# A change to a kernel

A Trainium2 kernel in raw Bass. Each change is traced through the code before it is run; then its result is given, and at the end why.

## The inputs

From the reference program:

~~~python
kernel_name = 'mk_xattn_seq_d2_seqx_r2_630cf9'
~~~

The reference program's inputs, by name, type and shape:

~~~text
x: float32 [32, 224, 512]
ctx_512: float32 [32, 750, 256]
L0_xattn_Wq: float32 [512, 512]
L0_xattn_bq: float32 [512]
L0_xattn_Wk: float32 [256, 512]
L0_xattn_bk: float32 [512]
L0_xattn_Wv: float32 [256, 512]
L0_xattn_bv: float32 [512]
L0_xattn_gamma: float32 [512]
L0_xattn_beta: float32 [512]
L1_xattn_Wq: float32 [512, 512]
L1_xattn_bq: float32 [512]
L1_xattn_Wk: float32 [256, 512]
L1_xattn_bk: float32 [512]
L1_xattn_Wv: float32 [256, 512]
L1_xattn_bv: float32 [512]
L1_xattn_gamma: float32 [512]
L1_xattn_beta: float32 [512]
~~~

## The kernel

This version passes the check below. Parts that the changes do not touch are left out, as marked.

~~~python
from contextlib import ExitStack
import concourse.bass as bass
from concourse import mybir
ALU = mybir.AluOpType
ACT = mybir.ActivationFunctionType
F32 = mybir.dt.float32
F32R = mybir.dt.float32r
LAYERS = 2
EPS = 1e-6
LOOP_TURNS = 2
LOOP_UNITS = 2 * LOOP_TURNS
R_HALF = 1
# ... lines 13 to 15 left out
def make_schedule(batches):
# ... lines 17 to 21 left out
    class Unit:
# ... lines 23 to 32 left out
        def first(self):
# ... lines 34 to 37 left out
        def n(self, d=0, m=1, add=0):
            if self.j is None:
                return m * count(self.u + d) + add
            return self.j * (LOOP_UNITS * m) + (m * (self.u + d) + add)
# ... lines 42 to 56 left out
def build_xattn(nc, x, ctx, weights, out):
    B, T, E = x.shape
    _, M, L = ctx.shape
    P = 128
    TP, TH = T // 2, 2
    MC = 6
    MP = M // MC
    EC, LC = E // P, L // P
    HALF = MC // 2
# ... lines 66 to 72 left out
    with ExitStack() as stack:
# ... lines 74 to 77 left out
        def sem(name):
            return stack.enter_context(nc.semaphore(name))
# ... lines 80 to 83 left out
        c_col = sb("c_col", [P, LAYERS, LC + 1])
# ... lines 85 to 90 left out
        bk_col = sb("bk_col", [P, LAYERS, EC])
        bq_sum = sb("bq_sum", [P, EC])
        bq_row = sb("bq_row", [P, E])
        bk_row = sb("bk_row", [P, E])
        ident = sb("ident", [P, P])
        ones = sb("ones", [P, 2])
# ... lines 97 to 100 left out
        raw = sb("raw", [P, 2, MC, L])
# ... lines 102 to 118 left out
        probs = sb("probs", [P, 4, MC, T])
        psum3 = sb("psum3", [P, HALF, T])
        psum_all = sb("psum_all", [P, T])
        oT_hi = sb("oT_hi", [P, LC, T], F32R)
        oT_lo = sb("oT_lo", [P, LC, T], F32R)
        y = sb("y", [P, 2, TH, E])
        z = sb("z", [P, LAYERS, TH, E])
        bn = sb("bn", [P, 2, TH, 6])
        mv = sb("mv", [P, 2, TH, 2])
        ve = sb("ve", [P, 2, TH])
        rstd = sb("rstd", [P, 2, TH])
        nmr = sb("nmr", [P, 2, TH])
        Wq_raw = [y[:, :, :, :].rearrange("p a h e -> p (a h) e"), Wq_next[:, :, :]]
        WqT = y_out[:, :, :, :].rearrange("p a h e -> p (a h) e")
        Wk_raw = [x1[:, 0, :, :], Wk_next[:, :, :]]
        Wv_raw = [x1[:, 1, :, :], Wv_next[:, :, :]]
        WkT = probs[:, 1, :, :].rearrange("p c t -> p (c t)")[:, 0:EC * (L + 1)].rearrange("p (f l) -> p f l", f=EC)
        score_bank = [bank("score_bank0"), bank("score_bank1")]
        t_bank = [bank("t_bank0"), bank("t_bank1")]
        oq_bank = [bank("oq_bank0"), bank("oq_bank1")]
        pv_bank = [bank("pv_bank0"), bank("pv_bank1")]
        r_psum = oq_bank[R_HALF][0:TP, T:T + TH]
# ... lines 141 to 143 left out
        k_loaded = [sem("k_loaded0"), sem("k_loaded1")]
        v_loaded = [sem("v_loaded0"), sem("v_loaded1")]
        b_loaded = [sem("b_loaded0"), sem("b_loaded1")]
        rows_loaded = [sem("rows_loaded0"), sem("rows_loaded1")]
        bv_loaded = sem("bv_loaded")
        wT_ready = sem("wT_ready")
# ... lines 150 to 162 stand in the diff
        x_loaded = [sem("x_loaded0"), sem("x_loaded1")]
        xb_loaded = sem("xb_loaded")
        cb_loaded = sem("cb_loaded")
        raw_loaded = [[sem("raw_loaded00"), sem("raw_loaded01")], [sem("raw_loaded10"), sem("raw_loaded11")]]
# ... lines 167 to 175 left out
        dot_done = sem("dot_done")
# ... lines 177 to 182 left out
        smax_done = sem("smax_done")
        exp_done = sem("exp_done")
        rsum_done = sem("rsum_done")
        probs_done = sem("probs_done")
        psum3_done = sem("psum3_done")
        psum1_done = sem("psum1_done")
        psum_done = sem("psum_done")
        o_ready = sem("o_ready")
# ... lines 191 to 212 left out
        def turns(eng, turn, first=FIRST):
# ... lines 214 to 234 left out
        def is_last(u):
            return u.j is None and u.u == LAST
# ... lines 237 to 240 left out
        fold_bank = [score_bank + pv_bank, [score_bank[1], score_bank[0]] + pv_bank]
# ... lines 242 to 244 left out
        a0, a1, a2, b0 = Unit(0), Unit(2), Unit(4), Unit(3)
# ... lines 246 to 252 left out
        def _(sp):
            def load_q(l):
                W = weights[l]
                Wq = W["Wq"].rearrange("(c p) f -> p c f", p=P)
                for half in range(2):
                    cols = slice(half * E // 2, (half + 1) * E // 2)
                    sp.dma_start(Wq_raw[l][:, :, cols], Wq[:, :, cols]).then_inc(q_loaded[l][half], 16)
            def load_k(l):
                W = weights[l]
                sp.dma_start(Wk_raw[l], W["Wk"].rearrange("(c p) f -> p c f", p=P)).then_inc(k_loaded[l], 16)
            def load_v(l):
                sp.dma_start(Wv_raw[l], weights[l]["Wv"].rearrange("(c p) e -> p c e", p=P)).then_inc(v_loaded[l], 16)
            def load_rows(l):
                W = weights[l]
                sp.dma_start(bv_row[:, l, :], W["bv"].partition_broadcast(P)).then_inc(rows_loaded[l], 16)
                sp.dma_start(gamma_row[:, l, :], W["gamma"].partition_broadcast(P)).then_inc(rows_loaded[l], 16)
                sp.dma_start(beta_row[:, l, :], W["beta"].partition_broadcast(P)).then_inc(rows_loaded[l], 16)
            def load_x(u):
# ... lines 271 to 275 left out
                sp.dma_start(x0[0:TP, u.slot], x[u.batch()].rearrange("(h p) e -> p h e", h=TH)).then_inc(x_loaded[u.slot], 16)
# ... lines 277 to 298 left out
            def load_ctx(u, l):
                if not u.real:
                    return
                if u.past(-4):
                    sp.wait_ge(o_ready, u.n(-1, 2, l - 1))
# ... lines 304 to 306 left out
                sp.dma_start(raw[0:MP, u.slot, :, cols], src[:, :, cols]).then_inc(raw_loaded[u.slot][l], 16)
# ... lines 308 to 320 left out
            def load_first_ctx():
                src = ctx[0].rearrange("(c p) l -> p c l", c=MC)
                for half in range(2):
                    of = slice(half * HALF, (half + 1) * HALF)
                    sp.dma_start(raw[0:MP, 0, of, :], src[:, of, :]).then_inc(raw_loaded[0][half], 16)
# ... lines 326 to 355 left out
        def _(pe):
            def transpose_weights(l, part):
                b = weight_bank[l][part]
                if part in (0, EC // 2):
                    pe.wait_ge(q_loaded[l][part // (EC // 2)], 16)
                elif part == EC:
                    pe.wait_ge(k_loaded[l], 16)
                if l == 0 and part >= EC:
                    pe.wait_ge(WqT_done, part - EC + 1)
                elif l and part == 0:
                    pe.wait_ge(w_done, 1)
                elif l and part < EC:
                    pe.wait_ge(smax_done, (0, 0, 4, 6)[part])
                elif l and part == EC:
                    pe.wait_ge(d_done, 1)
                if part < EC:
                    for e in range(EC):
                        ins = nc.tensor.transpose(b[:, e * P:(e + 1) * P], Wq_raw[l][:, e, part * P:(part + 1) * P], ident[:, :])
                else:
                    for f in range(2):
                        for c in range(LC):
                            at = f * L + c * P
                            ff = 2 * (part - EC) + f
                            ins = nc.tensor.transpose(b[:, at:at + P], Wk_raw[l][:, c, ff * P:(ff + 1) * P], ident[:, :])
                ins.then_inc(wT_ready, 1)
            def fold_weights(l, e):
                if e == 0:
                    pe.wait_ge(WqT_done, EC * (l + 1))
                    pe.wait_ge(WkT_done, 3 * (l + 1))
                    if l:
                        pe.wait_ge(bq_done, EC)
                if l and e >= 2:
                    pe.wait_ge(y_done, e - 1)
                b = fold_bank[l][e]
                for f in range(EC):
# ... lines 391 to 409 stand in the diff
                for e in range(EC):
                    ins = nc.tensor.transpose(b[:, e * P:(e + 1) * P], w_col[:, e:e + 1].to_broadcast([P, P]), ident[:, :])
                ins.then_inc(w_ready, 1)
            def transpose_first_x():
                pe.wait_ge(x_loaded[0], 16)
                for g in range(2):
                    for e in range(2):
                        for h in range(TH):
                            ee = 2 * g + e
                            ins = nc.tensor.transpose(first_x(g)[:, e, h * TP:(h + 1) * TP], x0[0:TP, 0, h, ee * P:(ee + 1) * P],
                                                      ident[0:TP, 0:TP])
                    ins.then_inc(x_turned, 1)
            def transpose_first_ctx(p):
# ... lines 423 to 426 left out
                for l in range(LC):
                    for c in range(2):
                        ins = nc.tensor.transpose(first_ctx(p)[:, l, c * MP:(c + 1) * MP], raw[0:MP, 0, 2 * p + c, l * P:(l + 1) * P],
                                                  ident[0:MP, 0:MP])
                ins.then_inc(ctx_turned, first_pieces[p])
            def transpose_x(u, g):
# ... lines 433 to 441 left out
                for e in range(2):
                    for h in range(TH):
                        at = e * T + h * TP
                        ee = 2 * g + e
                        ins = nc.tensor.transpose(b[:, at:at + TP], x_in(u, h)[:, ee * P:(ee + 1) * P],
                                                  ident[0:TP, 0:TP])
                ins.then_inc(xT_ready, 1)
            def spread_d(u):
                if not u.real:
                    return
                pe.wait_ge(dot_done, u.n(m=2))
# ... lines 453 to 459 left out
                for h in range(TH):
                    ins = nc.tensor.transpose(b[:, h * TP:(h + 1) * TP], d_col[0:TP, h:h + 1].to_broadcast([TP, P]),
                                              ident[0:TP, 0:TP])
                ins.then_inc(d_ready, 1)
            def q_product(u, l):
                if not u.real:
                    return
                if u.first and l == 0:
                    pe.wait_ge(A_lo_done, EC * (u.layer + 1))
                if u.first and u.layer == 0:
                    pe.wait_ge(ctxT_lo_done, PIECES_OF_PAIR[l])
                if u.past(-2):
                    pe.wait_ge(oT_lo_done, u.n(-2, 2, l - 1))
                    if l == R_HALF:
                        pe.wait_ge(resid_done, u.n(-2, 2))
                o = oq_bank[l][:, 0:T]
                for e in range(EC):
                    if l == 0 and e % 2 == 0:
                        pe.wait_ge(xT_hi_done, u.n(m=2, add=e // 2 - 1))
                    nc.tensor.matmul(o, A_hi[:, u.layer, e, l * P:(l + 1) * P], xT_hi[:, u.par, e, :], start=(e == 0), stop=False)
                    nc.tensor.matmul(o, A_lo[:, u.layer, e, l * P:(l + 1) * P], xT_hi[:, u.par, e, :], start=False, stop=False)
                for e in range(EC):
                    if l == 0 and e % 2 == 0:
                        pe.wait_ge(xT_lo_done, u.n(m=2, add=e // 2 - 1))
                    ins = nc.tensor.matmul(o, A_hi[:, u.layer, e, l * P:(l + 1) * P], xT_lo[:, u.par, e, :],
                                           start=False, stop=(e == EC - 1))
                ins.then_inc(q_ready, 1)
            def score_product(u, p):
# ... lines 488 to 492 left out
                if u.past(-1) or p == 2:
                    pe.wait_ge(smax_done, u.n(m=6, add=2 * p - 8))
                b = score_bank[(u.pair0() + p) % 2]
                for c in range(2):
# ... lines 497 to 503 left out
                    for l in range(LC):
                        if p == 0 and c == 0:
                            pe.wait_ge(qT_lo_done, u.n(m=2, add=l - 1))
                        ins = nc.tensor.matmul(o, cT_hi[:, u.slot, l, cols], qT_lo[:, l, :], start=False, stop=(l == LC - 1))
                ins.then_inc(s_ready, 1)
            def o_product(u, l):
                if not u.real or is_last(u):
                    return
                cols = slice(l * P, (l + 1) * P)
                if u.layer == 0:
                    pe.wait_ge(raw_loaded[u.slot][l], u.turns(16))
                if u.at(1).real:
                    pe.wait_ge(qT_lo_done, u.n(1, 2, l - 1))
                elif u.past(-1):
                    pe.wait_ge(resid_done, u.n(-1, 2))
                o = oq_bank[l][:, 0:T]
                for c in range(MC):
                    if l == 0 and c % HALF == 0:
                        pe.wait_ge(probs_done, u.n(m=2, add=c // HALF - 1))
                    ins = nc.tensor.matmul(o, raw[0:MP, u.slot, c, cols], probs[0:MP, u.par4, c, :],
                                           start=(c == 0), stop=(c == MC - 1))
                if l == R_HALF:
                    pe.wait_ge(psum_done, u.n())
                    for h in range(TH):
                        ins = nc.tensor.matmul(r_psum[:, h:h + 1], psum_all[0:MP, h * TP:(h + 1) * TP], ones[0:MP, 0:1],
                                               start=True, stop=True)
                ins.then_inc(o_ready, 1)
            def pv_product(u, h, at_end=False):
# ... lines 532 to 537 left out
                if u.first and u.layer == 0:
                    pe.wait_ge(bq_done, h + 1)
# ... lines 540 to 546 left out
                for l in range(LC):
                    if h == 0:
                        pe.wait_ge(oT_lo_done, u.n(m=2, add=l - 1))
                    ins = nc.tensor.matmul(o, oT_lo[:, l, rows], Wv_hi[:, u.layer, l, :], start=False, stop=(l == LC - 1))
                ins.then_inc(pv_ready, 1)
            def last_o_product(u):
                pe.wait_ge(resid_done, u.n(-1, 2))
                for c in range(MC):
                    pe.wait_ge(last_probs_done, c + 1)
                    for l in range(LC):
                        ins = nc.tensor.matmul(oq_bank[l][:, 0:T], raw[0:MP, u.slot, c, l * P:(l + 1) * P], probs[0:MP, u.par4, c, :],
                                               start=(c == 0), stop=(c == MC - 1))
                        if c == MC - 1:
                            ins.then_inc(o_ready, 1)
                pe.wait_ge(psum_done, u.n())
                for h in range(TH):
                    ins = nc.tensor.matmul(last_r[:, h:h + 1], psum_all[0:MP, h * TP:(h + 1) * TP], ones[0:MP, 0:1],
                                           start=True, stop=True)
                ins.then_inc(last_r_ready, 1)
            def opening():
                pe.wait_ge(consts_ready, 4)
                for part in range(6):
                    transpose_weights(0, part)
                fold_weights(0, 0)
                transpose_first_x()
# ... lines 572 to 579 stand in the diff
                q_product(a0, 1)
                score_product(a0, 0)
# ... lines 582 to 603 stand in the diff
                score_product(a1, 2)
                transpose_x(b0, 1)
                q_product(b0, 0)
                q_product(b0, 1)
                o_product(a1, 0)
# ... lines 609 to 611 left out
                o_product(a1, 1)
                score_product(b0, 2)
                q_product(a2, 0)
# ... lines 615 to 618 left out
                q_product(a2, 1)
                o_product(b0, 0)
            opening()
            def turn(i, j):
                a, b = units(i, j)
                score_product(a(+0), 0)
                o_product(b(-1), 1)
# ... lines 626 to 630 left out
                q_product(b(+0), 0)
# ... lines 632 to 637 left out
                o_product(a(+0), 1)
                score_product(b(+0), 2)
                q_product(a(+1), 0)
# ... lines 641 to 643 left out
                q_product(a(+1), 1)
                o_product(b(+0), 0)
# ... lines 646 to 650 left out
        def _(act):
            for l in range(LAYERS):
                W = weights[l]
                act.dma_start(bq_col[:, l, :], W["bq"].rearrange("(c p) -> p c", p=P),
                              allow_slow_non_contiguous=True).then_inc(b_loaded[l], 16)
                act.dma_start(bk_col[:, l, :], W["bk"].rearrange("(c p) -> p c", p=P),
                              allow_slow_non_contiguous=True).then_inc(b_loaded[l], 16)
            def load_rows(first):
                W = weights[0]
                if first == 0:
                    act.dma_start(bq_row[:, :], W["bq"].partition_broadcast(P)).then_inc(bqk_rows_loaded, 16)
                    act.dma_start(bk_row[:, :], W["bk"].partition_broadcast(P)).then_inc(bqk_rows_loaded, 16)
                elif first == 1:
                    act.dma_start(gamma_row[:, 0, :], W["gamma"].partition_broadcast(P)).then_inc(rows_loaded[0], 16)
# ... lines 665 to 670 stand in the diff
                act.wait_ge(b_loaded[l], 16 * 2)
                act.activation(WkT[:, :, L:L + 1], bk_col[:, l, :].unsqueeze(2), ACT.Identity).then_inc(WkT_done, 1)
                for g in range(2):
                    b = weight_bank[l][EC + g]
                    act.wait_ge(wT_ready, 6 * l + EC + g + 1)
                    act.activation(WkT[:, 2 * g:2 * g + 2, 0:L], b[:, :].rearrange("p (f l) -> p f l", f=2),
                                   ACT.Identity).then_inc(WkT_done, 1)
            def A_hi_part(l, e):
                act.wait_ge(A_ready, EC * l + e + 1)
                act.activation(A_hi[:, l, e, :], fold_bank[l][e][:, 0:L], ACT.Identity).then_inc(A_hi_done, 1)
            def Wv_hi_part(l):
                act.wait_ge(v_loaded[l], 16)
                act.activation(Wv_hi[:, l, :, :], Wv_raw[l], ACT.Identity).then_inc(Wv_hi_done, 1)
# ... lines 684 to 686 left out
            def ctxT_hi(u, g):
                if u.layer or not u.real:
                    return
                act.wait_ge(ctx_turned, u.batch(PIECES, g + 1))
                if u.j is not None or u.batch0 >= 2:
                    act.wait_ge(s_ready, u.n(-1, 3, PAIRS_OF_PIECE[g] - 3))
                cols = piece(g)
                act.activation(cT_hi[:, u.slot, :, cols], turned_ctx(g)[:, :, 0:cols.stop - cols.start],
                               ACT.Identity).then_inc(ctxT_hi_done, 1)
            def xT_hi_part(u, g):
                if not u.real:
                    return
                if u.layer:
                    act.wait_ge(xT_ready, u.batch(2, g + 1))
                    src = t_bank[0][:, 0:2 * T].rearrange("p (e t) -> p e t", e=2)
                else:
                    act.wait_ge(x_turned, u.batch(2, g + 1))
                    src = first_x(g) if u.first else turned_x(g)
# ... lines 705 to 707 left out
            def d_out(u):
# ... lines 709 to 711 left out
                if u.past(-1):
                    act.wait_ge(smax_done, u.n(-1, 6))
                act.activation(d_row[:, :], t_bank[0][:, 0:T], ACT.Identity).then_inc(d_done, 1)
            def q_hi(u, l):
                if not u.real:
                    return
                act.wait_ge(q_ready, u.n(m=2, add=l - 1))
# ... lines 719 to 725 stand in the diff
                if not u.real or is_last(u):
                    return
                act.wait_ge(smax_done, u.n(m=6, add=HALF * (half + 1) - 6))
                for c in range(HALF * half, HALF * (half + 1)):
                    ins = act.activation(probs[0:MP, u.par4, c, :], probs[0:MP, u.par4, c, :], ACT.Exp,
                                         bias=neg_max[0:MP, u.par4, c:c + 1], scale=-1.0, accum_out=ssum[0:MP, u.par4, c:c + 1])
                ins.then_inc(exp_done, 1)
            def last_exp(u, c):
                act.wait_ge(smax_done, u.n(m=6, add=c + 1 - 6))
                act.activation(probs[0:MP, u.par4, c, :], probs[0:MP, u.par4, c, :], ACT.Exp,
                               bias=neg_max[0:MP, u.par4, c:c + 1], scale=-1.0,
                               accum_out=ssum[0:MP, u.par4, c:c + 1]).then_inc(last_exp_done, 1)
            def normalise(u, half):
                if not u.real or is_last(u):
                    return
                act.wait_ge(rsum_done, u.n(m=2, add=half - 1))
                for c in range(HALF * half, HALF * (half + 1)):
                    ins = act.activation(probs[0:MP, u.par4, c, :], probs[0:MP, u.par4, c, :], ACT.Identity,
                                         scale=rsum[0:MP, u.par4, c:c + 1])
                ins.then_inc(probs_done, 1)
            def o_hi(u, l, at_end=False):
                if not u.real or is_last(u) != at_end:
                    return
                act.wait_ge(o_ready, u.n(m=2, add=l - 1))
                if u.past(-1) and l == 0:
                    act.wait_ge(pv_ready, u.n(-1, 2))
                act.activation(oT_hi[:, l, :], oq_bank[l][:, 0:T], ACT.Identity).then_inc(oT_hi_done, 1)
            def standardise(u, h, at_end=False):
# ... lines 754 to 756 left out
                if u.past(-2):
                    act.wait_ge(zg_done, u.n(-2, 2, h - 1))
                    if u.layer == 0:
                        act.wait_ge(xT_ready, u.batch(2))
                        act.wait_ge(dot_done, u.n(1, 2))
                act.activation(z[0:TP, u.layer, h, :], y[0:TP, u.par, h, :], ACT.Identity, bias=nmr[0:TP, u.par, h:h + 1],
                               scale=rstd[0:TP, u.par, h:h + 1]).then_inc(z_done, 1)
            def turn(i, j):
# ... lines 765 to 770 left out
                ctxT_hi(a(-1), 3)
# ... lines 772 to 778 left out
                normalise(a(-1), 0)
                normalise(a(-1), 1)
                q_hi(b(-1), 1)
                if j is None and i == 2:
                    Wv_hi_part(1)
# ... lines 784 to 790 left out
                ctxT_hi(a(+0), 0)
                q_hi(a(+0), 0)
                normalise(b(-1), 0)
                exps(b(-1), 1)
                normalise(b(-1), 1)
                q_hi(a(+0), 1)
# ... lines 797 to 837 stand in the diff
            standardise(unit_in_front, 0, True)
            standardise(unit_in_front, 1, True)
            o_hi(last_unit, 0, True)
            o_hi(last_unit, 1, True)
        @block.vector
        def _(dve):
            def WqT_out(l, part):
                if l and part == 0:
                    dve.wait_ge(w_ready, l)
                    dve.wait_ge(rows_loaded[0], 16 * 2)
                    dve.wait_ge(b_loaded[1], 16 * 2)
                dve.wait_ge(wT_ready, 6 * l + part + 1)
                b = weight_bank[l][part]
                if l:
                    dve.tensor_tensor(WqT[:, part, :], b[:, :], gamma_row[:, 0, :], ALU.mult).then_inc(WqT_done, 1)
                else:
                    dve.tensor_copy(WqT[:, part, :], b[:, :]).then_inc(WqT_done, 1)
            def sum_beta(part):
                if part:
                    dve.wait_ge(bq_done, part)
# ... lines 858 to 872 stand in the diff
                b = fold_bank[l][e]
# ... lines 874 to 882 stand in the diff
            def Wv_lo_part(l):
                dve.wait_ge(Wv_hi_done, l + 1)
                dve.tensor_tensor(Wv_lo[:, l, :, :], Wv_raw[l], Wv_hi[:, l, :, :].bitcast(F32), ALU.subtract).then_inc(Wv_lo_done, 1)
            def first_ctxT_lo(p):
# ... lines 887 to 901 left out
            def turn_ctx(u, g):
                if not u.real:
                    return
                if g == 0:
                    dve.wait_ge(cb_loaded, u.batch(CB_DMAS * 16))
                if g == 0:
                    dve.wait_ge(xT_lo_done, u.n(m=2))
                else:
                    dve.wait_ge(ctxT_lo_done, u.batch(PIECES, g))
                src = cb[:, :, :, :].rearrange("p l c s -> p l (c s)")[:, :, g * PC:(g + 1) * PC]
                dve.transpose(turned_ctx(g), src).then_inc(ctx_turned, 1)
# ... lines 913 to 919 left out
            def xT_lo_part(u, g):
# ... lines 921 to 923 left out
                src = t_bank[0][:, 0:2 * T].rearrange("p (e t) -> p e t", e=2) if u.layer else (first_x(g) if u.first else turned_x(g))
                dve.tensor_tensor(xT_lo[:, u.par, 2 * g:2 * g + 2, :], src,
                                  xT_hi[:, u.par, 2 * g:2 * g + 2, :].bitcast(F32), ALU.subtract).then_inc(xT_lo_done, 1)
            def dot(u, h):
                if not u.real:
                    return
# ... lines 930 to 936 stand in the diff
                        dve.wait_ge(z_done, u.n(-UNIT_GAP, 2))
                    if u.past(-1):
                        dve.wait_ge(d_ready, u.n(-1))
                if u.past(-1) or h:
                    dve.wait_ge(dot_done, u.n(m=2, add=h - 2))
                dve.tensor_tensor_reduce(dot_junk[0:TP, :], x_in(u, h), w_row[0:TP, u.layer, :], 1.0,
                                         c_col[0:TP, u.layer, LC:LC + 1], ALU.mult, ALU.add,
                                         d_col[0:TP, h:h + 1]).then_inc(dot_done, 1)
            def q_lo(u, l):
# ... lines 946 to 952 stand in the diff
                                         op0=ALU.add, op1=ALU.subtract).then_inc(qT_lo_done, 1)
            def score_max(u, c, at_end=False):
                if not u.real or is_last(u) != at_end:
                    return
                if c == 0:
# ... lines 958 to 964 stand in the diff
                b = score_bank[(u.pair0() + c // 2) % 2]
                dve.tensor_tensor_reduce(probs[0:MP, u.par4, c, :], b[0:MP, (c % 2) * T:(c % 2 + 1) * T], d_row[0:MP, :], -SCALE,
                                         3.4e38, ALU.add, ALU.min, neg_max[0:MP, u.par4, c:c + 1]).then_inc(smax_done, 1)
            def last_normalise(u, c):
                dve.wait_ge(last_exp_done, c + 1)
                dve.reciprocal(rsum[0:MP, u.par4, c:c + 1], ssum[0:MP, u.par4, c:c + 1]).then_inc(last_rsum_done, 1)
                dve.wait_ge(last_rsum_done, c + 1)
                dve.tensor_scalar(probs[0:MP, u.par4, c, :], probs[0:MP, u.par4, c, :], rsum[0:MP, u.par4, c:c + 1], None,
                                  ALU.mult).then_inc(last_probs_done, 1)
            def invert_sum(u, half):
                if not u.real or is_last(u):
                    return
                cols = slice(HALF * half, HALF * (half + 1))
                dve.wait_ge(exp_done, u.n(m=2, add=half - 1))
                dve.reciprocal(rsum[0:MP, u.par4, cols], ssum[0:MP, u.par4, cols]).then_inc(rsum_done, 1)
            def o_lo(u, l, at_end=False):
                if not u.real or is_last(u) != at_end:
                    return
                dve.wait_ge(oT_hi_done, u.n(m=2, add=l - 1))
                dve.tensor_tensor(oT_lo[:, l, :], oq_bank[l][:, 0:T], oT_hi[:, l, :].bitcast(F32),
                                  ALU.subtract).then_inc(oT_lo_done, 1)
            def residual(u, h, at_end=False):
                if not u.real or is_last(u) != at_end:
# ... lines 988 to 1046 left out
            def turn(i, j):
# ... lines 1048 to 1089 left out
                invert_sum(a(+0), 0)
# ... lines 1091 to 1093 left out
                dot(b(+0), 0)
                add_pv(b(-1), 0)
                q_lo(b(+0), 0)
                invert_sum(a(+0), 1)
                dot(b(+0), 1)
# ... lines 1099 to 1111 left out
                turn_ctx(a(+1), 0)
            for part in range(EC):
                WqT_out(0, part)
            A_lo_part(0, 0)
            xT_lo_part(a0, 0)
# ... lines 1117 to 1145 stand in the diff
            residual(a0, 0)
            sum_beta(3)
            residual(a0, 1)
            add_pv(a0, 0)
# ... lines 1150 to 1155 left out
            A_lo_part(1, 0)
            turn_x(a1, 0)
            shift(a0, 0)
            shift(a0, 1)
            A_lo_part(1, 1)
            xT_lo_part(a1, 0)
# ... lines 1162 to 1180 stand in the diff
            ctxT_lo(a1, 3)
            xT_lo_part(b0, 0)
            score_max(a1, 2)
# ... lines 1184 to 1186 left out
            invert_sum(a1, 0)
            score_max(a1, 5)
            xT_lo_part(b0, 1)
            dot(b0, 0)
            q_lo(b0, 0)
            invert_sum(a1, 1)
            dot(b0, 1)
# ... lines 1194 to 1200 left out
            Wv_lo_part(1)
            turn_ctx(a2, 0)
# ... lines 1203 to 1235 left out
        def _(pool):
            pool.memset(ident[:, :], 0.0).then_inc(consts_ready, 1)
            pool.memset(ones[:, :], 1.0).then_inc(consts_ready, 1)
            pool.memset(minus_half[:, :], -0.5).then_inc(consts_ready, 1)
            pool.memset(cb[:, :, CFULL, :], 0.0).then_inc(cb_cleared, 1)
            pool.wait_ge(consts_ready, 3)
# ... lines 1242 to 1262 stand in the diff
            def last_sum_probs(u):
                for c in range(1, MC):
                    pool.wait_ge(last_probs_done, c + 1)
                    of = probs[0:MP, u.par4, 0, :] if c == 1 else psum3[0:MP, 0, :]
                    to = psum3[0:MP, 0, :]
# ... lines 1268 to 1270 left out
                    if c == MC - 1:
                        pool.wait_ge(o_ready, u.n(-1, 2, R_HALF - 1))
                        to, done = psum_all[0:MP, :], psum_done
                    pool.tensor_tensor(to, of, probs[0:MP, u.par4, c, :], ALU.add).then_inc(done, 1)
# ... lines 1275 to 1278 left out
            def inverse_deviation(u):
                if not u.real or is_last(u):
# ... lines 1281 to 1284 left out
            def scale(u, h, at_end=False):
                if not u.real or is_last(u) or is_in_front(u) != at_end:
                    return
                pool.wait_ge(z_done, u.n(m=2, add=h - 1))
                if u.first and h == 0:
# ... lines 1290 to 1297 left out
            def add_beta(u, h, at_end=False):
                if not u.real or is_last(u) or is_in_front(u) != at_end:
# ... lines 1300 to 1303 left out
            def turn(i, j):
# ... lines 1305 to 1315 left out
                sum_thirds(a(+0))
                sum_two(a(+0))
                add_beta(a(-1), 1)
# ... lines 1319 to 1324 stand in the diff
                scale(unit_in_front, h, True)
            for h in range(TH):
                add_beta(unit_in_front, h, True)
            for h in range(TH):
                last_inverse_deviation(last_unit, h)
_NAMES = ("Wq", "bq", "Wk", "bk", "Wv", "bv", "gamma", "beta")
def kernel(**inputs):
# ... lines 1332 to 1343 left out
    weights = [{n: given(f"L{l}_xattn_{n}") for n in _NAMES} for l in range(LAYERS)]
    out = nc.dram_tensor("out_0_dram", x.shape, _mybir.dt.float32, kind="ExternalOutput").ap()
    build_xattn(nc, x, ctx, weights, out)
    r = _run(nc, [arrays], core_ids=[0])
    return r.results[0]["out_0_dram"]
~~~

## The check

Each version is built for the chip and then run in the instruction-level simulator with its race detector on. The run must end, and the outputs must be finite and agree with the reference within bounds. A version can fail by a data race, a semaphore race, a deadlock, NaN or inf, wrong values, a read of memory that it has not written, or a refusal by the build. The simulator fills memory that was never written with NaN and refuses most reads of bytes that still belong to an earlier tile.

## Change 1, to the kernel above

~~~diff
--- before.py
+++ after.py
@@ -150,13 +150,16 @@
         WqT_done = sem("WqT_done")
         WkT_done = sem("WkT_done")
         bqk_rows_loaded = sem("bqk_rows_loaded")
+        bk_row_loaded = sem("bk_row_loaded")
+        bq_spread = sem("bq_spread")
+        bq_row_done = sem("bq_row_done")
+        first_psum_done = sem("first_psum_done")
         bq_done = sem("bq_done")
         A_ready = sem("A_ready")
         A_hi_done = sem("A_hi_done")
         A_lo_done = sem("A_lo_done")
         w_ready = sem("w_ready")
         w_done = sem("w_done")
-        c_ready = sem("c_ready")
         c_done = sem("c_done")
         Wv_hi_done = sem("Wv_hi_done")
         Wv_lo_done = sem("Wv_lo_done")
@@ -391,19 +394,26 @@
                     ins = nc.tensor.matmul(b[:, 0:L + 1], WqT[:, f, e * P:(e + 1) * P], WkT[:, f, :],
                                            start=(f == 0), stop=(f == EC - 1))
                 ins.then_inc(A_ready, 1)
-            def fold_c():
-                l = 1
-                pe.wait_ge(b_loaded[l], 16 * 2)
-                pe.wait_ge(A_lo_done, EC * l + 1)
-                b = fold_bank[l][0]
-                for c in range(LC):
-                    for f in range(EC):
-                        nc.tensor.matmul(b[:, c:c + 1], WkT[:, f, c * P:(c + 1) * P], bq_sum[:, f:f + 1],
-                                         start=(f == 0), stop=(f == EC - 1))
+            def spread_bq():
+                pe.wait_ge(bq_done, EC)
+                pe.wait_ge(smax_done, MC)
                 for f in range(EC):
-                    ins = nc.tensor.matmul(b[:, LC:LC + 1], bk_col[:, l, f:f + 1].to_broadcast([P, P]), bq_sum[:, f:f + 1],
-                                           start=(f == 0), stop=(f == EC - 1))
-                ins.then_inc(c_ready, 1)
+                    ins = nc.tensor.transpose(score_bank[1][:, f * P:(f + 1) * P], bq_sum[:, f:f + 1].to_broadcast([P, P]), ident[:, :])
+                ins.then_inc(bq_spread, 1)
+            def first_o_product():
+                for half in range(2):
+                    pe.wait_ge(probs_done, half + 1)
+                    for l in range(LC):
+                        for c in range(half * HALF, (half + 1) * HALF):
+                            ins = nc.tensor.matmul(oq_bank[l][:, 0:T], raw[0:MP, 0, c, l * P:(l + 1) * P], probs[0:MP, 0, c, :],
+                                                   start=(c == 0), stop=(c == MC - 1))
+                        if half and l == 0:
+                            ins.then_inc(o_ready, 1)
+                pe.wait_ge(psum_done, 1)
+                for h in range(TH):
+                    ins = nc.tensor.matmul(r_psum[:, h:h + 1], psum_all[0:MP, h * TP:(h + 1) * TP], ones[0:MP, 0:1],
+                                           start=True, stop=True)
+                ins.then_inc(o_ready, 1)
             def fold_w(l):
                 pe.wait_ge(A_lo_done, EC * (l + 1))
                 b = fold_bank[l][2]
@@ -572,8 +582,8 @@
                 fold_weights(0, 1)
                 fold_weights(0, 2)
                 transpose_first_ctx(0)
+                fold_weights(0, 3)
                 transpose_first_ctx(1)
-                fold_weights(0, 3)
                 transpose_first_ctx(2)
                 q_product(a0, 0)
                 fold_w(0)
@@ -582,22 +592,19 @@
                 spread_d(a0)
                 score_product(a0, 1)
                 score_product(a0, 2)
-                for part in range(EC):
+                for part in range(6):
                     transpose_weights(1, part)
-                o_product(a0, 0)
-                o_product(a0, 1)
-                transpose_weights(1, EC)
-                transpose_weights(1, EC + 1)
+                first_o_product()
                 pv_product(a0, 0)
                 pv_product(a0, 1)
                 for e in range(EC):
                     fold_weights(1, e)
-                fold_c()
+                q_product(a1, 0)
+                q_product(a1, 1)
                 fold_w(1)
-                q_product(a1, 0)
+                spread_bq()
                 spread_d(a1)
-                q_product(a1, 1)
-                pe.wait_ge(c_done, LC + 2)
+                pe.wait_ge(bq_row_done, 1)
                 score_product(a1, 0)
                 transpose_x(b0, 0)
                 score_product(a1, 1)
@@ -665,6 +672,8 @@
                     act.dma_start(beta_row[:, 0, :], W["beta"].partition_broadcast(P)).then_inc(rows_loaded[0], 16)
                 else:
                     act.dma_start(bv_row[:, 0, :], W["bv"].partition_broadcast(P)).then_inc(bv_loaded, 16)
+                    act.wait_ge(c_done, LC + 1)
+                    act.dma_start(bk_row[:, :], weights[1]["bk"].partition_broadcast(P)).then_inc(bk_row_loaded, 16)
             def WkT_out(l):
                 if l:
                     act.wait_ge(w_ready, l)
@@ -719,7 +728,7 @@
                 if u.past(-1) and l == 0:
                     act.wait_ge(s_ready, u.n(-1, 3))
                 if u.first:
-                    act.wait_ge(c_done, LC + 2 if u.layer else l + 1)
+                    act.wait_ge(c_done, (LC + 1) * u.layer + l + 1)
                 act.activation(qT_hi[:, l, :], oq_bank[l][:, 0:T], ACT.Identity,
                                bias=c_col[:, u.layer, l:l + 1]).then_inc(qT_hi_done, 1)
             def exps(u, half):
@@ -797,41 +806,41 @@
                 ctxT_hi(a(+0), 1)
                 o_hi(b(-1), 0)
             WkT_out(0)
-            load_rows(0)
             A_hi_part(0, 0)
             xT_hi_part(a0, 0)
             xT_hi_part(a0, 1)
             A_hi_part(0, 1)
-            load_rows(1)
+            load_rows(0)
             A_hi_part(0, 2)
             first_ctxT_hi(0)
+            A_hi_part(0, 3)
             first_ctxT_hi(1)
-            A_hi_part(0, 3)
             first_ctxT_hi(2)
+            load_rows(1)
             q_hi(a0, 0)
             q_hi(a0, 1)
-            load_rows(2)
+            Wv_hi_part(0)
             d_out(a0)
             exps(a0, 0)
+            normalise(a0, 0)
             exps(a0, 1)
-            normalise(a0, 0)
             normalise(a0, 1)
-            Wv_hi_part(0)
+            load_rows(2)
+            WkT_out(1)
             o_hi(a0, 0)
             o_hi(a0, 1)
-            WkT_out(1)
             A_hi_part(1, 0)
             xT_hi_part(a1, 0)
             A_hi_part(1, 1)
             xT_hi_part(a1, 1)
+            A_hi_part(1, 2)
             standardise(a0, 0)
             standardise(a0, 1)
-            A_hi_part(1, 2)
             A_hi_part(1, 3)
             ctxT_hi(a1, 0)
             q_hi(a1, 0)
+            ctxT_hi(a1, 1)
             q_hi(a1, 1)
-            ctxT_hi(a1, 1)
             turns(act, turn, 2)
             for c in range(MC):
                 last_exp(last_unit, c)
@@ -858,15 +867,21 @@
                 b = weight_bank[1][part]
                 dve.tensor_tensor_reduce(z[:, 1, 0, :], b[:, :], beta_row[:, 0, :], 1.0, bq_col[:, 1, part:part + 1],
                                          ALU.mult, ALU.add, bq_sum[:, part:part + 1]).then_inc(bq_done, 1)
-            def fold_c(c):
+            def fold_c(l, c):
                 if c == 0:
-                    dve.wait_ge(k_loaded[0], 16)
-                    dve.wait_ge(bqk_rows_loaded, 16 * 2)
-                else:
-                    dve.wait_ge(c_done, c)
-                of = Wk_raw[0][:, c, :] if c < LC else bk_row[:, :]
+                    dve.wait_ge(k_loaded[l], 16)
+                    if l:
+                        dve.wait_ge(bq_row_done, 1)
+                        dve.wait_ge(bk_row_loaded, 16)
+                    else:
+                        dve.wait_ge(bqk_rows_loaded, 16 * 2)
+                if c or l:
+                    dve.wait_ge(c_done, (LC + 1) * l + c)
+                if l:
+                    dve.wait_ge(dot_done, 2 * TH)
+                of = Wk_raw[l][:, c, :] if c < LC else bk_row[:, :]
                 dve.tensor_tensor_reduce(dot_junk[:, :], of, bq_row[:, :], 1.0, 0.0, ALU.mult, ALU.add,
-                                         c_col[:, 0, c:c + 1]).then_inc(c_done, 1)
+                                         c_col[:, l, c:c + 1]).then_inc(c_done, 1)
             def A_lo_part(l, e):
                 if l and e == 0:
                     dve.wait_ge(w_ready, l)
@@ -874,9 +889,10 @@
                 dve.wait_ge(A_hi_done, EC * l + e + 1)
                 dve.tensor_tensor(A_lo[:, l, e, :], b[:, 0:L], A_hi[:, l, e, :].bitcast(F32), ALU.subtract)
                 dve.tensor_copy(w_col[:, e:e + 1], b[:, L:L + 1]).then_inc(A_lo_done, 1)
-            def take_c():
-                dve.wait_ge(c_ready, 1)
-                dve.tensor_copy(c_col[:, 1, :], fold_bank[1][0][:, 0:LC + 1]).then_inc(c_done, 1)
+            def take_bq_row():
+                dve.wait_ge(bq_spread, 1)
+                dve.wait_ge(c_done, LC + 1)
+                dve.tensor_copy(bq_row[:, :], score_bank[1][:, 0:E]).then_inc(bq_row_done, 1)
             def take_w(l):
                 dve.wait_ge(w_ready, l + 1)
                 dve.tensor_copy(w_row[:, l, :], fold_bank[l][2][:, 0:E]).then_inc(w_done, 1)
@@ -930,7 +946,7 @@
                 if h == 0:
                     if u.first:
                         dve.wait_ge(w_done, u.layer + 1)
-                        dve.wait_ge(c_done, LC + 1 + u.layer)
+                        dve.wait_ge(c_done, (LC + 1) * (u.layer + 1))
                     if u.layer == 0:
                         dve.wait_ge(x_loaded[u.slot], u.turns(16))
                     else:
@@ -946,7 +962,7 @@
                 if not u.real:
                     return
                 if u.first:
-                    dve.wait_ge(c_done, LC + 2 if u.layer else l + 1)
+                    dve.wait_ge(c_done, (LC + 1) * u.layer + l + 1)
                 dve.wait_ge(qT_hi_done, u.n(m=2, add=l - 1))
                 dve.scalar_tensor_tensor(out=qT_lo[:, l, :], in0=oq_bank[l][:, 0:T],
                                          scalar=c_col[:, u.layer, l:l + 1], in1=qT_hi[:, l, :].bitcast(F32),
@@ -958,7 +974,7 @@
                     dve.wait_ge(d_done, u.n())
                     if u.past(-4):
                         dve.wait_ge(o_ready, u.n(-4, 2))
-                        dve.wait_ge(psum3_done, u.n(-4))
+                        dve.wait_ge(psum_done, u.n(-4))
                 if c % 2 == 0:
                     dve.wait_ge(s_ready, u.n(m=3, add=c // 2 - 2))
                     dve.sem_inc(wait_alone, 1)
@@ -1117,29 +1133,29 @@
             xT_lo_part(a0, 1)
             A_lo_part(0, 1)
             A_lo_part(0, 2)
-            fold_c(0)
             first_ctxT_lo(0)
+            A_lo_part(0, 3)
             first_ctxT_lo(1)
-            A_lo_part(0, 3)
-            fold_c(1)
-            fold_c(2)
+            fold_c(0, 0)
             first_ctxT_lo(2)
+            fold_c(0, 1)
             q_lo(a0, 0)
+            fold_c(0, 2)
             take_w(0)
             dot(a0, 0)
             q_lo(a0, 1)
             dot(a0, 1)
+            Wv_lo_part(0)
             for c in range(MC):
                 score_max(a0, c)
+            invert_sum(a0, 0)
             WqT_out(1, 0)
-            invert_sum(a0, 0)
             WqT_out(1, 1)
+            WqT_out(1, 2)
             invert_sum(a0, 1)
-            WqT_out(1, 2)
             WqT_out(1, 3)
             sum_beta(0)
             sum_beta(1)
-            Wv_lo_part(0)
             o_lo(a0, 0)
             sum_beta(2)
             o_lo(a0, 1)
@@ -1162,19 +1178,22 @@
             turn_x(a1, 1)
             xT_lo_part(a1, 1)
             A_lo_part(1, 2)
+            dot(a1, 0)
+            turn_ctx(a1, 0)
             A_lo_part(1, 3)
-            turn_ctx(a1, 0)
-            take_c()
-            take_w(1)
-            dot(a1, 0)
             dot(a1, 1)
             ctxT_lo(a1, 0)
+            turn_ctx(a1, 1)
             q_lo(a1, 0)
-            turn_ctx(a1, 1)
             ctxT_lo(a1, 1)
             q_lo(a1, 1)
+            take_w(1)
+            take_bq_row()
             turn_ctx(a1, 2)
+            fold_c(1, 0)
             ctxT_lo(a1, 2)
+            fold_c(1, 1)
+            fold_c(1, 2)
             score_max(a1, 0)
             turn_ctx(a1, 3)
             score_max(a1, 1)
@@ -1242,21 +1261,33 @@
             pool.affine_select(out=ident[:, :], in_=ident[:, :], compare_op=ALU.not_equal, fill=1.0, base=0,
                                pattern=[[-1, P]], channel_multiplier=1).then_inc(consts_ready, 1)
             pool.wait_ge(consts_ready, 4)
+            def first_sum_probs():
+                halves = [(probs[0:MP, 0, 0, :], 1), (psum3[0:MP, 0, :], 2), (psum3[0:MP, 0, :], 3), (psum3[0:MP, 0, :], 4),
+                          (psum3[0:MP, 0, :], 5)]
+                for k, (of, c) in enumerate(halves):
+                    if c in (1, HALF):
+                        pool.wait_ge(probs_done, 1 + c // HALF)
+                    if k:
+                        pool.wait_ge(first_psum_done, k)
+                    if c == MC - 1:
+                        pool.tensor_tensor(psum_all[0:MP, :], of, probs[0:MP, 0, c, :], ALU.add).then_inc(psum_done, 1)
+                    else:
+                        pool.tensor_tensor(psum3[0:MP, 0, :], of, probs[0:MP, 0, c, :], ALU.add).then_inc(first_psum_done, 1)
             def sum_thirds(u):
-                if not u.real or is_last(u):
+                if not u.real or is_last(u) or u.first and u.layer == 0:
                     return
                 pool.wait_ge(probs_done, u.n(m=2))
                 pool.tensor_tensor(psum3[0:MP, :, :], probs[0:MP, u.par4, 0:HALF, :], probs[0:MP, u.par4, HALF:MC, :],
                                    ALU.add).then_inc(psum3_done, 1)
             def sum_two(u):
-                if not u.real or is_last(u):
-                    return
-                pool.wait_ge(psum3_done, u.n())
+                if not u.real or is_last(u) or u.first and u.layer == 0:
+                    return
+                pool.wait_ge(psum3_done, u.n(add=-1))
                 pool.tensor_tensor(psum3[0:MP, 0, :], psum3[0:MP, 0, :], psum3[0:MP, 1, :], ALU.add).then_inc(psum1_done, 1)
             def sum_probs(u):
-                if not u.real or is_last(u):
-                    return
-                pool.wait_ge(psum1_done, u.n())
+                if not u.real or is_last(u) or u.first and u.layer == 0:
+                    return
+                pool.wait_ge(psum1_done, u.n(add=-1))
                 if u.past(-1):
                     pool.wait_ge(o_ready, u.n(-1, 2, R_HALF - 1))
                 pool.tensor_tensor(psum_all[0:MP, :], psum3[0:MP, 0, :], psum3[0:MP, 2, :], ALU.add).then_inc(psum_done, 1)
@@ -1319,6 +1350,7 @@
                 inverse_deviation(b(-1))
                 sum_probs(a(+0))
                 scale(b(-1), 0)
+            first_sum_probs()
             turns(pool, turn)
             last_sum_probs(last_unit)
             for h in range(TH):
~~~

### Trace

1. Hunks in order.
 - Semaphores: four added, `c_ready` removed.
 - PE: the matmul `fold_c` goes. `spread_bq` (score_bank[1]) and `first_o_product` (both oq banks) come in. `opening` is reordered.
 - ACT: a `bk_row` reload for layer 1, new `c_done` thresholds, and a new order.
 - DVE: `fold_c(l, c)`, `take_bq_row`, `dot` and `q_lo` thresholds, `score_max` on `psum_done`, and a new order.
 - Pool: `first_sum_probs`. The three sum helpers skip the first unit, and their `psum3_done` and `psum1_done` counts use `add=-1`.

2. What are the units? `ctxT_hi` returns when `u.layer` is set, yet it is called for a1. `transpose_x` through t_bank is used for b0. So a0, a1 and a2 are layer 0, and b0 = Unit(3) is the first of layer 1. Counts from `n` are a0=1, a1=2, b0=3, as the passing constants agree (`smax_done` 6 after a0). `first` itself is left out.

3. Does `dot(a1, 0)`, now ahead of `take_w(1)`, wait for `w_done` 2 on its own queue? That wait sits under `if u.first`. a1 is layer 0 and not the opening unit, so it is skipped. Its `dot_done` threshold is 4-2=2 (a0's two), and `d_ready` is 1 from `spread_d(a0)`. No cycle. b0 waits `w_done` 2 and `c_done` 6; `take_w(1)` and `fold_c(1, 0..2)` precede it on DVE.

4. `c_done` values. Layer 0 `fold_c` gives 1, 2, 3; layer 1 gives 4, 5, 6. `fold_c(1,0)` waits 3, then 4, then 5. `q_hi(b0, l)` waits 4+l, which is the increment for c_col[:,1,l]. `dot(a0)` waits 3. dot_junk is shared: `fold_c(1,*)` waits `dot_done` 4, which both dots of a1 supply before it, and `dot(b0,0)` waits `c_done` 6. Write-after-write is closed both ways.

5. Values of the new c. The transpose of `bq_sum[:, f:f+1].to_broadcast` puts bq_sum[j, f] at column f*P+j on every partition, which is the order of a feature row. `Wk_raw[1][:, c, :]` holds row c*P+p, so the reduction gives sum over f of Wk*bq into c_col[p,1,c]. For c=2 it is bk·bq on every partition. These are the quantities of the removed matmuls.

6. bq_row and bk_row. `take_bq_row` waits `c_done` 3, after the last layer 0 read of bq_row. The ACT DMA into bk_row also waits `c_done` 3, and `fold_c(1,0)` waits `bk_row_loaded` 16. The wait in ACT's `load_rows(2)` needs DVE's `fold_c(0,2)`, which stands before `take_w(0)`, and its inputs come from `load_rows(0)`, issued earlier. No cycle. Wk_next is read later than before; its declaration is left out, and no printed line writes it after the load.

7. score_bank[1]. fold_bank[1][0] is that bank. `spread_bq` comes after `fold_w(1)`, which waits `A_lo_done` 8, so both readers of the fold are finished; `smax_done` 6 covers a0's scores. DVE reads it after `bq_spread`. `score_product(a1,0)` waits `bq_row_done` 1. No engine overlap in the bank.

8. `first_o_product`. Half 0 opens bank 0 with c=0,1,2 and bank 1 likewise; half 1 continues c=3,4,5. The two open groups lie in different banks, so by the Trainium skill's PSUM page neither start clears the other's bits. `o_ready` becomes 1 after l=0, c=5, and 2 after the r products, so `o_hi(a0,0)` and `o_hi(a0,1)` see complete banks. The r start clears bits of bank 1 only after its group has ended, and data stays.

9. Its missing waits. The `raw_loaded` waits went away; the same PE queue has transposed all six chunks of raw slot 0, whose own waits are left out but unchanged. oq readers: `probs_done` follows smax, which follows `s_ready`, which needed both `qT_lo_done`, hence `qT_hi_done` too. Closed.

10. Pool. k=0 adds probs 0 and 1 after `probs_done` 1. k=1 waits `first_psum_done` 1 and adds 2. k=2 waits `probs_done` 2 and adds 3. k=3 adds 4. k=4 waits 4 and writes psum_all, `psum_done` 1. The sum covers six chunks. For a1, `sum_two` waits 2-1=1, the first `psum3_done`; `sum_probs` likewise, and it also waits `o_ready` 2, after the r products read `psum_all`. In the loop both counts shift by the same one. All are SBUF operands.

11. `score_max` now waits `psum_done` n(-4). For a0 this is the only true signal, since `psum3_done` no longer counts it. `o_ready` n(-4,2) already required it, so no new cycle.

12. Six `transpose_weights(1, *)` before the o product. Parts 2 and 3 wait smax 4 and 6, and part 4 waits `d_done` 1, which matches t_bank[0]. The weight_bank list is left out. `WqT_out(1,2)` before `invert_sum(a0,1)` needs wT 9, which PE can reach on smax 4. ACT does exps 0, normalise 0, exps 1; rsum 1 comes before the WqT work. `WkT_out(1)` writes probs slot 1 after `w_ready` 1, when layer 0's folds are over; the Pool and PE use slot 0 here.

13. Other order. `q_product(a1, *)` ahead of `fold_w(1)` waits `oT_lo_done` 1 and 2 and `resid_done` 2, all earlier on DVE. `q_lo(a1)` precedes `take_w(1)` and `take_bq_row`; PE issues q, fold_w, spread_bq in the same order. `A_hi_part(1,2)` before `standardise` needs `y_done` 1 from `add_pv(a0,0)`, independent of z. `turn_ctx(a1,0)` before `A_lo_part(1,3)` needs `xT_lo_done` 4 and `cb_loaded`; the buffer's declaration is left out. `Wv_lo_part(0)` needs `Wv_hi_part(0)`, which ACT issues before `d_out(a0)`. Closed.

14. Weighing: no printed line fails. The riskiest new access is the `spread_bq` write into score_bank[1], closed by `fold_w(1)`'s `A_lo_done` 8 on the same queue, and by `bq_row_done` before the scores. What remains is unseen aliasing of Wk_next, turned_ctx and weight_bank. The forecast is a pass.

Verdict before the run: it passes the check (chance of passing: 80 in 100).

### Result

The version passed the check.

## Why change 1 passed

A near version deadlocked:

~~~text
DeadlockException: Deadlock detected!
simulate(): machine quiescent with 17 timeline(s) still parked — deadlock:
  Core 0: DVE waits for ACT, ACT waits for PE, PE waits for PL, PL waits for DVE.
  The program has branches, so an instruction said to be still to come may never run.
  Core 0: DVE is stuck at I-5161 (TensorTensor, kernel.py:1000): oT_hi_done (Sem165) is 1 and must be >= 2. ACT I-3870 (Activation, kernel.py:761) would add 1, but ACT is stuck at it; 46 more instructions would add to it.
[cut]
~~~

From that version to this one:

~~~diff
--- before.py
+++ after.py
@@ -975,5 +975,5 @@
                     if u.past(-4):
                         dve.wait_ge(o_ready, u.n(-4, 2))
-                        dve.wait_ge(psum3_done, u.n(-4))
+                        dve.wait_ge(psum_done, u.n(-4))
                 if c % 2 == 0:
                     dve.wait_ge(s_ready, u.n(m=3, add=c // 2 - 2))
@@ -1283,10 +1283,10 @@
                 if not u.real or is_last(u) or u.first and u.layer == 0:
                     return
-                pool.wait_ge(psum3_done, u.n())
+                pool.wait_ge(psum3_done, u.n(add=-1))
                 pool.tensor_tensor(psum3[0:MP, 0, :], psum3[0:MP, 0, :], psum3[0:MP, 1, :], ALU.add).then_inc(psum1_done, 1)
             def sum_probs(u):
                 if not u.real or is_last(u) or u.first and u.layer == 0:
                     return
-                pool.wait_ge(psum1_done, u.n())
+                pool.wait_ge(psum1_done, u.n(add=-1))
                 if u.past(-1):
                     pool.wait_ge(o_ready, u.n(-1, 2, R_HALF - 1))
@@ -1351,4 +1351,5 @@
                 sum_probs(a(+0))
                 scale(b(-1), 0)
+            first_sum_probs()
             turns(pool, turn)
             last_sum_probs(last_unit)
~~~

The place most easily broken is `psum_done`. The first unit is now excluded from `sum_thirds`, `sum_two` and `sum_probs` by `u.first and u.layer == 0`, yet `first_o_product` still has `pe.wait_ge(psum_done, 1)` before its second `o_ready` increment. The added call `first_sum_probs()`, placed before `turns(pool, turn)`, supplies that 1.

The near version defined the helper without calling it. PE then stops at `psum_done`, so `o_ready` stays 1. ACT stops at `o_hi(a0, 1)`, which needs 2, and DVE stops at `o_lo(a0, 1)`: the message's `oT_hi_done` "is 1 and must be >= 2". Pool has gone on to later work that waits for DVE, which closes the printed cycle. Pool's exact wait is not printed.

The `add=-1` lines guard the next stall. With a0 skipped, a1's `psum3_done` and `psum1_done` are 1, while `u.n()` is 2. Pool would wait for increments standing behind it on its own queue (not run). `u.n(add=-1)` matches. In `score_max`, the old `psum3_done` wait was also one unit late. `psum_done` still counts every unit.

The deciding rule comes from the code: each threshold must be one that the increments the queues actually issue can reach without first passing that wait.

On a chip. No chip run of this version is shown, and a pass in the simulator leaves that open.

The trace in hindsight. The forecast was right. Step 10 decided it: it runs all five additions of `first_sum_probs`, reaches `psum_done` 1 and checks a1's shifted counts, 2-1=1. Step 8 pairs this with `o_ready` 2.

Step 11 is false in "the only true signal": for a0, `o_ready` 2 also carries it, since PE waits for `psum_done` 1 first, as the step's next sentence admits.

Steps 6, 9, 12, 13 and 14 leave parts on lines left out: Wk_next, the raw waits, the weight_bank list, `y_done` and turned_ctx. The pass settles those doubts for the simulator only. Step 14 ranks `spread_bq` as riskiest, while the near version broke at the Pool count.

To carry over. When one unit is taken out of shared helpers and given its own routine, check that the routine is called on its queue before the dependants' work, and recount every wait on the semaphores that unit no longer increments.
